# Tail of the fused attention and FFN kernel: last output tile split into two column halves, with the closing work on all engines reordered around it

A Trainium2 kernel in raw Bass, reviewed for correctness before it was run.

## The reference

~~~python
import numpy as np
import jax
import jax.numpy as jnp
def _softmax(x, axis=-1):
    return jax.nn.softmax(x, axis=axis)
def _gelu(x):
    return jax.nn.gelu(x, approximate=True)
def _silu(x):
    return jax.nn.silu(x)
def _sigmoid(x):
    return jax.nn.sigmoid(x)
def _layernorm(x, axis=-1, eps=1e-05):
    m = jnp.mean(x, axis=axis, keepdims=True)
    v = jnp.var(x, axis=axis, keepdims=True)
    return (x - m) / jnp.sqrt(v + eps)
def _scatter_add(tgt, idx, src, axis=0):
    return tgt.at[idx].add(src)
def _segment_sum(src, seg, n):
    return jax.ops.segment_sum(src, seg, n)
kernel_name = 'mk_recurrent_d1_jaxref_r4_6f8e87'
def setup_inputs(seed: int=0):
    np.random.seed(seed)
    _w = jnp.asarray
    def _L0_attn_setup():
        import jax, jax.numpy as jnp
        import numpy as np
        B, N, H = (1, 1024, 512)
        NH, HD = (16, H // 16)
        WINDOW = 1024
        EPS = 1e-06
        THETA = 10000.0
        NEG = -1e+30
        def rmsnorm(x, w):
            var = jnp.mean(jnp.square(x.astype(jnp.float32)), axis=-1, keepdims=True)
            return (x * jax.lax.rsqrt(var + EPS)).astype(w.dtype) * w
        def rotate_half(x):
            x1, x2 = (x[..., :x.shape[-1] // 2], x[..., x.shape[-1] // 2:])
            return jnp.concatenate((-x2, x1), axis=-1)
        key = jax.random.key(seed)
        k1, k2, k3 = jax.random.split(key, 3)
        x = jax.random.normal(k1, (B, N, H), dtype=jnp.float32)
        w_qkv = jax.random.normal(k2, (H, 3 * H), dtype=jnp.float32) * (1.0 / np.sqrt(H))
        w_out = jax.random.normal(k3, (H, H), dtype=jnp.float32) * (1.0 / np.sqrt(H))
        q_gamma = jnp.ones((HD,), dtype=jnp.float32)
        k_gamma = jnp.ones((HD,), dtype=jnp.float32)
        return {'x': x, 'w_qkv': w_qkv, 'w_out': w_out, 'q_gamma': q_gamma, 'k_gamma': k_gamma}
    _L0_attn_in = _L0_attn_setup()
    def _L0_ffn_setup():
        import jax, jax.numpy as jnp
        import numpy as np
        DIM = 512
        HID = 1408
        ZERO_POINT = 128.0
        def _qlinear(x, wq, scale):
            W = (wq.astype(jnp.float32) - ZERO_POINT) * scale[:, None]
            return jnp.einsum('bsd,hd->bsh', x, W)
        key = jax.random.key(seed)
        ks = jax.random.split(key, 7)
        B, S = (4, 512)
        sg = jax.random.uniform(ks[1], (HID,)) * (0.02 / np.sqrt(DIM)) + 0.0001
        su = jax.random.uniform(ks[3], (HID,)) * (0.02 / np.sqrt(DIM)) + 0.0001
        sd = jax.random.uniform(ks[5], (DIM,)) * (0.02 / np.sqrt(HID)) + 0.0001
        return {'x': jax.random.normal(ks[0], (B, S, DIM), dtype=jnp.float32), 'wq_gate': jax.random.randint(ks[2], (HID, DIM), 0, 64, dtype=jnp.int32), 's_gate': sg, 'wq_up': jax.random.randint(ks[4], (HID, DIM), 0, 64, dtype=jnp.int32), 's_up': su, 'wq_down': jax.random.randint(ks[6], (DIM, HID), 0, 64, dtype=jnp.int32), 's_down': sd}
    _L0_ffn_in = _L0_ffn_setup()
    _d = {'L0_attn_x': _L0_attn_in['x'], 'L0_attn_w_qkv': _L0_attn_in['w_qkv'], 'L0_attn_w_out': _L0_attn_in['w_out'], 'L0_attn_q_gamma': _L0_attn_in['q_gamma'], 'L0_attn_k_gamma': _L0_attn_in['k_gamma'], 'L0_ffn_wq_gate': _L0_ffn_in['wq_gate'], 'L0_ffn_s_gate': _L0_ffn_in['s_gate'], 'L0_ffn_wq_up': _L0_ffn_in['wq_up'], 'L0_ffn_s_up': _L0_ffn_in['s_up'], 'L0_ffn_wq_down': _L0_ffn_in['wq_down'], 'L0_ffn_s_down': _L0_ffn_in['s_down']}
    _x0 = _d['L0_attn_x']
    _d['L0_attn_x'] = jax.random.normal(jax.random.fold_in(jax.random.key(seed), 1), (4, 512, 512), dtype=_x0.dtype)
    del _x0
    return _d
def reference(L0_attn_x, L0_attn_w_qkv, L0_attn_w_out, L0_attn_q_gamma, L0_attn_k_gamma, L0_ffn_wq_gate, L0_ffn_s_gate, L0_ffn_wq_up, L0_ffn_s_up, L0_ffn_wq_down, L0_ffn_s_down):
    def _L0_attn_ref(x, w_qkv, w_out, q_gamma, k_gamma):
        import jax, jax.numpy as jnp
        import numpy as np
        B, N, H = (1, 1024, 512)
        NH, HD = (16, H // 16)
        WINDOW = 1024
        EPS = 1e-06
        THETA = 10000.0
        NEG = -1e+30
        def rmsnorm(x, w):
            var = jnp.mean(jnp.square(x.astype(jnp.float32)), axis=-1, keepdims=True)
            return (x * jax.lax.rsqrt(var + EPS)).astype(w.dtype) * w
        def rotate_half(x):
            x1, x2 = (x[..., :x.shape[-1] // 2], x[..., x.shape[-1] // 2:])
            return jnp.concatenate((-x2, x1), axis=-1)
        b, n, _ = x.shape
        qkv = jnp.einsum('bnh,hm->bnm', x, w_qkv)
        q, k, v = jnp.split(qkv, 3, axis=-1)
        q = q.reshape(b, n, NH, HD).transpose(0, 2, 1, 3)
        k = k.reshape(b, n, NH, HD).transpose(0, 2, 1, 3)
        v = v.reshape(b, n, NH, HD).transpose(0, 2, 1, 3)
        q = rmsnorm(q, q_gamma)
        k = rmsnorm(k, k_gamma)
        inv_freq = 1.0 / THETA ** (jnp.arange(0, HD, 2, dtype=jnp.float32) / HD)
        t = jnp.arange(n, dtype=jnp.float32)
        freqs = t[:, None] * inv_freq[None, :]
        emb = jnp.concatenate((freqs, freqs), axis=-1)
        cos = jnp.cos(emb)[None, None, :, :]
        sin = jnp.sin(emb)[None, None, :, :]
        q = q * cos + rotate_half(q) * sin
        k = k * cos + rotate_half(k) * sin
        kv_len = k.shape[-2]
        q_idx = jnp.arange(n)[:, None] + (kv_len - n)
        k_idx = jnp.arange(kv_len)[None, :]
        mask = (q_idx >= k_idx) & (q_idx - k_idx <= WINDOW)
        scores = jnp.einsum('bhqd,bhkd->bhqk', q, k) / np.sqrt(HD)
        scores = jnp.where(mask[None, None, :, :], scores, NEG)
        attn = jax.nn.softmax(scores, axis=-1)
        out = jnp.einsum('bhqk,bhkd->bhqd', attn, v)
        out = out.transpose(0, 2, 1, 3).reshape(b, n, H)
        return jnp.einsum('bnh,hm->bnm', out, w_out)
    def _L0_ffn_ref(x, wq_gate, s_gate, wq_up, s_up, wq_down, s_down):
        import jax, jax.numpy as jnp
        import numpy as np
        DIM = 512
        HID = 1408
        ZERO_POINT = 128.0
        def _qlinear(x, wq, scale):
            W = (wq.astype(jnp.float32) - ZERO_POINT) * scale[:, None]
            return jnp.einsum('bsd,hd->bsh', x, W)
        gate = _qlinear(x, wq_gate, s_gate)
        gate = jax.nn.silu(gate)
        up = _qlinear(x, wq_up, s_up)
        return _qlinear(gate * up, wq_down, s_down)
    x = L0_attn_x
    xn = _layernorm(x, axis=-1)
    s = _L0_attn_ref(xn, L0_attn_w_qkv, L0_attn_w_out, L0_attn_q_gamma, L0_attn_k_gamma)
    g = _silu(_L0_ffn_ref(xn, L0_ffn_wq_gate, L0_ffn_s_gate, L0_ffn_wq_up, L0_ffn_s_up, L0_ffn_wq_down, L0_ffn_s_down))
    x = x + s * g
    return x
_drawn_inputs = setup_inputs
def setup_inputs(seed=0):
    import zlib
    import numpy as np
    out = dict(_drawn_inputs(seed))
    spreads = {'L0_attn_q_gamma': (1.0, 0.6), 'L0_attn_k_gamma': (1.0, 0.6)}
    factors = {'L0_attn_w_qkv': 8.0,
     'L0_attn_w_out': 8.0,
     'L0_ffn_s_gate': 8.0,
     'L0_ffn_s_up': 8.0,
     'L0_ffn_s_down': 8.0}
    for name, (base, spread) in spreads.items():
        noise = np.random.default_rng([zlib.crc32(name.encode()), seed]).standard_normal(out[name].shape)
        drawn = base * np.exp(spread * noise) if base else spread * noise
        out[name] = jnp.asarray(drawn.astype(out[name].dtype))
    for name, factor in factors.items():
        out[name] = (out[name] * factor).astype(out[name].dtype)
    return out
~~~

## The kernel before

This version passed the check below.

Parts that the change does not touch are left out, as marked.

~~~python
from contextlib import ExitStack
import numpy as np
import concourse.bass as bass
from concourse import mybir
ALU = mybir.AluOpType
ACT = mybir.ActivationFunctionType
AX = mybir.AxisListType
F32 = mybir.dt.float32
F32R = mybir.dt.float32r
BF16 = mybir.dt.bfloat16
I32 = mybir.dt.int32
B, N, H = 4, 512, 512
NH = 16
HD = H // NH
P = 128
TB = N // P
KT = H // P
G = 4
HG = NH // G
GC = HG * HD
HID = 1408
MT = HID // P
LN_EPS, RMS_EPS, THETA, NEG, ZERO = 1e-5, 1e-6, 10000.0, -1e30, 128.0
SCALE = 1.0 / float(np.sqrt(HD))
VW = 2 * HD + 1
KS = 3 * HD
VR = 3
ST_OPS = [[(0, 0, 512)], [(1, 0, 384), (3, 384, 128)], [(2, 0, 256)]]
TURN = ()
SM_OPS = [[(0, 1, 2, 3)], [(0, 1), (2, 3)], [(0,), (1,), (2,), (3,)], [(0,), (1,), TURN, (2,), (3,)]]
SM_BASE = [sum(len(o) for o in SM_OPS[:t]) for t in range(TB)]
SM_UNIT = sum(len(o) for o in SM_OPS)
NOP = len(ST_OPS)
ST_W = [sum(o[2] for o in ops) for ops in ST_OPS]
ST_AT = [sum(ST_W[:e]) for e in range(NOP)]
UO = HG * NOP
RING = 4
AT_XR, AT_CG, AT_KST, AT_MX, AT_GU = (v // 4 for v in (65536, 131456, 164704, 193568, 210016))
WG = 2 * KT * 3 * GC
NW = 2 * P
HALVES = 2 * MT
FIRST = (-3, -5, -5, -5)
PER_BEAT = ((2, 2, 2, 2, 2, 2, 2, 2, 2, 2, 1, 1),) + ((1, 2, 2, 2, 2, 2, 2, 2, 2, 1, 1, 1, 1, 1),) * 3
CHUNKS = ((0, 4), (4, 8), (8, MT))
NC = len(CHUNKS)
# ... lines 46 to 54 left out
def build(nc, x, w_qkv, w_out, q_gamma, k_gamma, w_gu, s_gate, s_up, w_down, s_down,
          cos_tab, sin_tab, ident, mask_w, s_dram, rd_dram, wg_dram, hf_dram, out):
    top = ExitStack()
    with top:
        def sem(name):
            return top.enter_context(nc.semaphore(name))
        def tiles(stack):
            def sb(name, shape, dt=F32):
                return stack.enter_context(nc.sbuf_tensor(name, shape, dt))
            return sb
        psum = [top.enter_context(nc.psum_tensor(f"bank{n}", [P, 512], F32)) for n in range(8)]
        QKV_PS, GU_PS, X_PS, W_PS, ST_PS, PV_PS = psum[0], psum[1], psum[2:4], psum[4], psum[5:7], psum[7]
        DN_PS, LATE_PS = psum[0:4], psum[4:8]
# ... lines 68 to 191 left out
        LAST = B * G - 1
        SPLIT_AT = (-8, -6, -5, -4, -3)
        LOAD_WD = {45 + m: m for m in range(MT)}
        LOAD_HF = {53: (0,), 54: (1,), 55: (2,), 57: (3,), 58: (4,), 59: (5,),
                   61: (6,), 62: (7,), 63: (8,), 64: (9, 10, 11)}
        SPLIT_HF = {54: (0,), 55: (1,), 56: (2,), 59: (3,), 60: (4,), 61: (5,), 64: (6, 7)}
        DOWN_AT = {57: ((0, 0, 4),), 58: ((0, 4, 8),), 59: ((0, 8, MT), (1, 0, 3)), 60: ((1, 3, 8),),
                   61: ((1, 8, MT), (2, 0, 4)), 62: ((2, 4, 8),), 63: ((2, 8, MT),)}
        LATE_SPLIT = {0: (8,), 1: (9,), 2: (10,), 3: (11,)}
        for b in range(2, B):
            LATE_SPLIT.update({4 * (b - 1) + t: tuple(2 * NC * b + v for v in part)
                               for t, part in ((1, (0, 1, 2)), (2, (3, 4)), (3, (5,)))})
        def halves(c):
            for b in range(B):
                rel = c - 16 * b - FIRST[b]
                if 0 <= rel < len(PER_BEAT[b]):
                    first = HALVES * b + sum(PER_BEAT[b][:rel])
                    return list(range(first, first + PER_BEAT[b][rel]))
            return []
        def half_at(c, index):
            found = halves(c)[index:index + 1]
            return found[0] if found else None
        def there(index, count):
            return not isinstance(index, int) or 0 <= index < count
        SM_A, SM_B, SM_C = [(0,), (0,), (0,), (0, 1)], [(), (1,), (1,), (3,)], [(), (), (2, 3), (4,)]
        SM_T = [(), (), (), (2,)]
        NB = B * G * TB
        def at(c, first):
            d, t = divmod(c - first, 16)
            return (d, t) if t < TB else (0, None)
        def xt_at(c):
            if c < 0:
                return [(0, c + 7)] if 0 <= c + 7 < TB else []
            b, k = c // 16 + 1, c % 16 - 9
            return [(b, 2 * k), (b, 2 * k + 1)] if k in (0, 1) and b < B else []
        def xt_bank(b, t):
            return GU_PS if b and t % 2 else W_PS
        def ln_at(r, c):
            if isinstance(r, int) and r == 0 and c < TB - 8:
                return 0, c + 8
            b, t = r + 1 + c // 16, c % 16 - 4
            t = t if 0 <= t < TB else None
            return (b, t) if there(b, B) else (b, None)
        def sm_count(r, c):
            return SM_UNIT * 4 * r + SM_UNIT * (c // 4) + SM_BASE[c % 4]
        def int_at(q):
            a = q % 2
            return pf[:, a * N:(a + 1) * N] if q < 6 else stage[:, (2 + a) * N:(3 + a) * N]
        def load_x(eng, b, t):
            eng.dma_start(xr[:, t, :], x[b, t * P:(t + 1) * P, :]
                          if isinstance(b, int) else
                          x[bass.ds(b, 1), t * P:(t + 1) * P, :].rearrange("o p d -> (o p) d")
                          ).then_inc(x_in[t], 16)
        @block.sync
        def _(sp):
            def load_w(g):
                cols = slice(g * KT * 3 * GC, (g + 1) * KT * 3 * GC)
                sp.dma_start(stage[:, cols], w_qkv[:, cols]).then_inc(w_in[g], 16)
            load_x(sp, 0, 0)
            load_w(0)
# ... lines 252 to 263 left out
            sp.dma_start(sgu[:, 1, :], s_up).then_inc(sc_in, 16)
            sp.dma_start(sdb[:], s_down.to_broadcast([P, H])).then_inc(sd_in, 16)
            def int_load(q):
                wait(sp, wgc_ok, q - 1)
# ... lines 268 to 307 left out
            def den_out(i):
                wait(sp, rd_ok, i)
                sp.dma_start(den16[:], oraw[2 * HD:VW, :, :].rearrange("o h (a n) -> o (h a) n", n=HG * TB)
                             ).then_inc(d_in, 16)
            def den_in(i):
                sp.wait_ge(rd_ok, i + 1)
                sp.dma_start(rd_dram[0:1, :].rearrange("o (p n) -> (o p) n", n=HG * TB),
# ... lines 315 to 328 left out
            def s_store(b, t):
                sp.wait_ge(s_ev, 4 * b + t + 1)
                dst = s_dram[b, t * P:(t + 1) * P, :] if isinstance(b, int) else \
                    s_dram[bass.ds(b, 1), t * P:(t + 1) * P, :].rearrange("o p d -> (o p) d")
                sp.dma_start(dst, s_sb[:, t % 2, :]).then_inc(s_out[t % 2], 16)
            def beat(r, c):
# ... lines 335 to 358 left out
                if k == 1 and there((c - 5) // 4, B * G):
                    den_in((c - 5) // 4)
                next_load(half_at(c, 0))
                hidden_store(half_at(c, 0))
                if k == 1 and there((c - 5) // 4, B * G):
                    den_back((c - 5) // 4)
                if c in LOAD_WD:
                    m = LOAD_WD[c]
                    sp.wait_ge(qkv_full, 52 if m < 6 else 56)
                    load_wd(m)
                for v in LOAD_HF.get(c, ()):
                    if v < 2 * NC:
                        sp.wait_ge(qkv_full, 60 if v < NC else NB)
                    else:
                        sp.wait_ge(tk_full, NB)
                        sp.wait_ge(st_full, NOP * 60)
                    for a in range(2):
                        sp.wait_ge(hf_out[a], 16 * ((MT * (v // (2 * NC) + 1) + 1 - a) // 2))
                    load_hf(v)
            run_beats(sp, beat)
            def load_xs(b, t):
                rows = slice(t * P, (t + 1) * P)
                for a, src in ((0, x), (1, s_dram)):
                    v = src[b, rows, :] if isinstance(b, int) else \
                        src[bass.ds(b, 1), rows, :].rearrange("o p d -> (o p) d")
                    sp.dma_start(xs[:, t, a, :], v).then_inc(xs_in[t], 16)
            def store(b, t):
                sp.wait_ge(res_ok, 4 * b + t + 1)
                v = out[b, t * P:(t + 1) * P, :] if isinstance(b, int) else \
                    out[bass.ds(b, 1), t * P:(t + 1) * P, :].rearrange("o p d -> (o p) d")
                sp.dma_start(v, res[:, t % 2, :]).then_inc(r_out[t % 2], 16)
            sp.wait_ge(pv_ok, NOP * NB)
            for a in range(2):
                sp.wait_ge(s_out[a], 16 * (2 * (B - 1) + 1))
            load_xs(0, 0)
            load_xs(0, 1)
            den_in(LAST)
            den_back(LAST)
            load_xs(0, 2)
            load_xs(0, 3)
            for n in range(B * TB):
                b, t = divmod(n, TB)
                if t == 0 and 0 < b < B - 1:
                    sp.wait_ge(dn_full, 4 * b)
                    for v in range(2 * NC):
                        load_hf(2 * NC * (b + 1) + v)
                if TB + 1 < n <= 2 * TB + 1:
                    s_store(B - 1, n - TB - 2)
                if n:
                    store(*divmod(n - 1, TB))
                    if n - 1 + TB < B * TB:
                        nb, nt = divmod(n - 1 + TB, TB)
                        if nb == B - 1:
                            wait(sp, s_out[nt % 2], 16 * (2 * (B - 1) + nt // 2 + 2))
                        load_xs(nb, nt)
            store(B - 1, TB - 1)
            for n in range(2):
                sp.wait_ge(r_out[n], 16 * 2 * B)
        @block.gpsimd
        def _(pool):
            pool.memset(kst[KS:KS + 1, :, :, :].bitcast(F32), 1.0).then_inc(ones_ok, 1)
            pool.wait_ge(ones_ok, 1)
            pool.memset(half[:], -0.5).then_inc(ones_ok, 1)
            pool.memset(sq[:, :, :, HD:HD + 1], HD * RMS_EPS).then_inc(ones_ok, 1)
            pool.memset(va[:, :, :, :, 2 * HD:VW].bitcast(F32), 1.0).then_inc(ones_ok, 1)
            pool.wait_ge(ones_ok, 4)
            def tables():
                pool.wait_ge(c_in, 16 * 5)
                for a in range(2):
                    for t in range(TB):
                        pool.tensor_tensor(cg[:, t, a, :], ctab[:, t, :], gam[:, a, :], ALU.mult).then_inc(tab_ok, 1)
                        for lo, hi in ((0, HD // 2), (HD // 2, 0)):
                            pool.tensor_tensor(sg[:, t, a, lo:lo + HD // 2], stab[:, t, lo:lo + HD // 2],
                                               gam[:, a, hi:hi + HD // 2], ALU.mult).then_inc(tab_ok, 1)
                pool.wait_ge(tab_ok, 2 * TB * 3)
            def gate_scales():
                pool.wait_ge(sc_in, 32)
                pool.tensor_scalar(hsc[:, 0, :], sgu[:, 0, :], 0.5, None, ALU.mult).then_inc(sc_ok, 1)
                pool.wait_ge(sc_ok, 1)
                pool.tensor_tensor(hsc[:, 1, :], hsc[:, 0, :], sgu[:, 1, :], ALU.mult).then_inc(sc_ok, 1)
            def rstd_block(b, t):
                n = 4 * b + t
# ... lines 441 to 445 left out
            def rope(n, s, t):
# ... lines 447 to 449 left out
                pool.tensor_tensor(ra[:, 0], qn[:, s], cg[:, t].rearrange("p a (o d) -> p a o d", o=1).to_broadcast(
                    [P, 2, HG, HD]), ALU.mult)
                for lo, hi in ((0, hh), (hh, 0)):
                    op = pool.tensor_tensor(
                        rb[:, 0, :, :, lo:lo + hh], qn[:, s, :, :, hi:hi + hh],
                        sg[:, t, :, lo:lo + hh].rearrange("p a (o d) -> p a o d", o=1).to_broadcast(
                            [P, 2, HG, hh]), ALU.mult)
                op.then_inc(rope_ok, 1)
            def keep_past(j, e):
# ... lines 459 to 464 left out
            def out_sum(i):
                wait(pool, og_in, 16 * 2 * HG * (i + 1))
                wait(pool, onl_ok, i)
                pool.tensor_tensor(on[:], oh[:], ol[:], ALU.add).then_inc(os_ok, 1)
            def norm(i):
                pool.wait_ge(os_ok, i + 1)
                wait(pool, rb_in, 16 * (i + 1))
                pool.tensor_tensor(on[:], on[:], rdb[:], ALU.mult).then_inc(on_ok, 1)
            def beat(r, c):
                j, k = 16 * r + c, c % 4
# ... lines 475 to 479 left out
                    rope(j + 6, (c + 6) % 2, (c + 6) % 4)
                if there(j, NB):
                    keep_past(j, 1)
                b, t = ln_at(r, c)
                if t is not None:
                    rstd_block(b, t)
                if c == -7:
                    tables()
                if c == -4:
                    gate_scales()
                if k == 1 and there(4 * r + (c - 5) // 4, B * G):
                    out_sum(4 * r + (c - 5) // 4)
                if k == 3 and there(4 * r + (c - 7) // 4, B * G):
                    norm(4 * r + (c - 7) // 4)
                if there(j, NB):
                    keep_past(j, 2)
            run_beats(pool, beat)
            out_sum(LAST)
            norm(LAST)
        @block.scalar
        def _(act):
            def split_w(g):
                act.wait_ge(w_in[g], 16)
                if g < G:
                    act.activation(wq[:, g, 0].rearrange("p k n -> p (k n)"),
                                   stage[:, g * KT * 3 * GC:(g + 1) * KT * 3 * GC], ACT.Copy).then_inc(w_hi, 1)
                else:
                    act.activation(wo_h[:].rearrange("p k n -> p (k n)"), stage[:, G * KT * 3 * GC:],
                                   ACT.Copy).then_inc(w_hi, 1)
# ... lines 509 to 563 left out
            def s_evac(b, t, bank=W_PS):
                n = 4 * b + t
                act.wait_ge(wo_full, n + 1)
                wait(act, s_out[t % 2], 16 * (2 * b + t // 2 + 1))
                act.activation(s_sb[:, t % 2, :], bank[:], ACT.Copy).then_inc(s_ev, 1)
            def gate(qq):
                if qq is None or qq % 2:
                    return
                n = qq // 2
                wait(act, sc_ok, 1)
# ... lines 574 to 577 left out
            def high(v):
                b, a, (m0, m1) = v // (2 * NC), v // NC % 2, CHUNKS[v % NC]
                if v == NC:
                    act.wait_ge(gu_full, HALVES * B)
                    act.wait_ge(qkv_full, NB)
                if v == 2 * NC:
                    act.wait_ge(st_full, NOP * NB)
                if v == 3 * NC:
                    act.wait_ge(pv_ok, NOP * NB)
                if b > 1 and v % (2 * NC) == 0:
                    act.wait_ge(dn_full, 4 * (b - 1))
                s = 2 * (b % 2) + a
                act.wait_ge(hf_in[v % (2 * NC)], 16 * (b + 1))
                act.activation(ht_h[s][:, m0:m1, :], hf_raw[s][:, m0:m1, :], ACT.Copy).then_inc(hh_ok, 1)
            def outer(b, t):
                n = 4 * b + t
                act.wait_ge(y_ok, n + 1)
                wait(act, sgx_ok, n - 1)
                act.activation(gt[:, t % 2, :], yt[:, t % 2, :], ACT.Silu).then_inc(g_ok, 1)
            def beat(r, c):
                j, k = 16 * r + c, c % 4
                attend, turned = there(j, NB), there(j + 5, NB)
                if c == 0 and isinstance(r, int) and r == 0:
                    act.wait_ge(w_lo, G + 1)
                d_s, t_s = at(c, 20)
                s_on = t_s is not None and there(r + d_s, B)
                def q_out():
                    if turned:
                        q_evac(j + 5, (c + 5) // 4 % 2, (c + 5) % 4)
                def o_out():
                    if there(j - 1, NB):
# ... lines 609 to 623 left out
                if k == 0 and (c - 8) // 4 % 4 != G - 1 and there(4 * r + (c - 8) // 4, B * G):
                    o_high(4 * r + (c - 8) // 4, (c - 8) // 4 % 4)
                if isinstance(r, int) and r == 0 and -6 <= c <= -3:
                    split_w(c + 7)
                o_out()
# ... lines 629 to 641 left out
                    o_high(4 * r + (c - 7) // 4, G - 1)
                for v in SPLIT_HF.get(c, ()):
                    high(v)
            act.sem_inc(s_out[0], 16)
            act.sem_inc(s_out[1], 16)
            split_w(0)
            run_beats(act, beat)
            for n in range(B * TB):
                b, t = divmod(n, TB)
                for v in LATE_SPLIT.get(n, ()):
                    high(v)
                outer(b, t)
                if n == 3:
                    o_high(LAST, G - 1)
                if TB < n <= 2 * TB:
                    s_evac(B - 1, n - TB - 1, LATE_PS[n - TB - 1])
        @block.vector
        def _(dve):
            def split_w(g):
                dve.wait_ge(w_hi, g + 1)
                if g < G:
                    dve.tensor_tensor(wq[:, g, 1].rearrange("p k n -> p (k n)"),
                                      stage[:, g * KT * 3 * GC:(g + 1) * KT * 3 * GC],
                                      wq[:, g, 0].rearrange("p k n -> p (k n)").bitcast(F32),
                                      ALU.subtract).then_inc(w_lo, 1)
                else:
                    dve.tensor_tensor(wo_l[:].rearrange("p k n -> p (k n)"), stage[:, G * KT * 3 * GC:],
                                      wo_h[:].rearrange("p k n -> p (k n)").bitcast(F32),
                                      ALU.subtract).then_inc(w_lo, 1)
            def ln_stats(b, t):
# ... lines 672 to 678 left out
                dve.wait_ge(ln_a, n + 1)
                dve.tensor_scalar(ve[:, s, 0:1], mv[:, s, 1:2], LN_EPS, None, ALU.add).then_inc(ln_v, 1)
            def ln_apply(b, t):
                n = 4 * b + t
                s = t % 2
                dve.wait_ge(ln_r, n + 1)
                dve.tensor_scalar(xr[:, t, :], xr[:, t, :], mv[:, s, 0:1], rstd[:, s, 0:1],
                                  ALU.subtract, ALU.mult).then_inc(xn_ok, 1)
            def xt_low(b, t):
                n = 4 * b + t
                dve.wait_ge(xt_hi, n + 1)
                cols = slice(t * P, (t + 1) * P)
                dve.tensor_tensor(xnt_l[:, :, cols], xt_bank(b, t)[:].rearrange("p (k n) -> p k n", k=KT),
                                  xnt_h[:, :, cols].bitcast(F32), ALU.subtract).then_inc(xt_lo, 1)
            def squares(n, s):
                dve.wait_ge(sq_ok, n + 1)
                wait(dve, rr_ok, n - 1)
                dve.tensor_reduce(ss[:, s, :], sq[:, s], AX.X, ALU.add).then_inc(ss_ok, 1)
            def v_low(n, v, t):
                dve.wait_ge(vh_ok, n + 1)
# ... lines 699 to 701 left out
            def unit_rms(n, s):
                dve.wait_ge(rr_ok, n + 1)
                wait(dve, rope_ok, n - 1)
                dve.tensor_tensor(qn[:, s].rearrange("p a h d -> p (a h) d"),
                                  QKV_PS[:, 0:2 * GC].rearrange("p (h d) -> p h d", d=HD),
                                  rr[:, s, :].rearrange("p (h o) -> p h o", o=1).to_broadcast([P, 2 * HG, HD]),
                                  ALU.mult).then_inc(qn_ok, 1)
            def rope_sum(n, s):
                dve.wait_ge(rope_ok, n + 1)
                wait(dve, tl_ok, n - 1)
                wait(dve, th_ok, n - 1)
                dve.tensor_tensor(qp[:, s, :], ra[:, 0].rearrange("p a h d -> p (a h d)"),
                                  rb[:, 0].rearrange("p a h d -> p (a h d)"), ALU.add).then_inc(qp_ok, 1)
            def t_low(n, s):
                dve.wait_ge(th_ok, n + 1)
# ... lines 717 to 723 left out
            def maxima(r, c, ops):
                qb, w = c % 4, (c % 4 + 1) * P
                for o in ops:
# ... lines 727 to 733 left out
                    if heads == TURN:
                        wait(dve, m0_in, 16 * (4 * r + c // 4))
                        dve.tensor_scalar(mrow0[:], bank[0:TB, 0:P], -1.0, None, ALU.mult).then_inc(sm_ok, 1)
                        continue
                    if qb == 0 and o == 0:
# ... lines 739 to 753 left out
            def gated(qq):
# ... lines 755 to 759 left out
                if qq % 2 == 0:
                    dve.scalar_tensor_tensor(g2[:, n % 2, :], g2[:, n % 2, :], 1.0, GU_PS[:],
                                             ALU.add, ALU.mult).then_inc(ga_ok, 1)
                else:
                    wait(dve, sc_ok, 2)
                    dve.wait_ge(ga_ok, n + 1)
                    dve.scalar_tensor_tensor(g2[:, n % 2, :], GU_PS[:], hsc[:, 1, m:m + 1], g2[:, n % 2, :],
                                             ALU.mult, ALU.mult).then_inc(hf_ok, 1)
            def gu_weights(qq):
                if qq is None or qq >= HALVES:
# ... lines 770 to 774 left out
                dve.tensor_scalar(wgu[:, s].rearrange("p k n -> p (k n)"), int_at(qq).bitcast(I32),
                                  -ZERO, None, ALU.add).then_inc(wgc_ok, 1)
            def wd_weights(m):
                dve.wait_ge(wd_in[m], 16)
                dve.tensor_scalar(wd[:, m, :], wd_raw[:, m, :], -ZERO, None, ALU.add).then_inc(wd_ok, 1)
            def low(v):
                s, (m0, m1) = 2 * (v // (2 * NC) % 2) + v // NC % 2, CHUNKS[v % NC]
                dve.wait_ge(hh_ok, v + 1)
                dve.tensor_tensor(ht_l[s][:, m0:m1, :], hf_raw[s][:, m0:m1, :],
                                  ht_h[s][:, m0:m1, :].bitcast(F32), ALU.subtract).then_inc(hl_ok, 1)
            def beat(r, c):
                j, k = 16 * r + c, c % 4
# ... lines 787 to 812 left out
                if mxs:
                    maxima(r, c + 4, SM_B[k])
                if isinstance(r, int) and r == 0 and c == -8:
                    dve.wait_ge(id_in, 16)
                    dve.tensor_copy(idr[:], idf[:]).then_inc(idr_ok, 1)
# ... lines 818 to 834 left out
                    p_low(j, 2)
                if t is not None:
                    ln_apply(b, t)
                if isinstance(r, int) and r == 0 and c in SPLIT_AT:
                    split_w(SPLIT_AT.index(c))
                gu_weights(half_at(c + 1, 0))
                gu_weights(half_at(c + 1, 1))
                if c - 1 in LOAD_WD:
                    wd_weights(LOAD_WD[c - 1])
                for v in SPLIT_HF.get(c, ()):
                    low(v)
            run_beats(dve, beat)
            def scaled(b, t):
                n = 4 * b + t
                dve.wait_ge(dn_full, n + 1)
                wait(dve, g_ok, n - 1)
                dve.tensor_tensor(yt[:, t % 2, :], DN_PS[t][:], sdb[:], ALU.mult).then_inc(y_ok, 1)
            def finish(b, t):
                n = 4 * b + t
                s = t % 2
                dve.wait_ge(g_ok, n + 1)
                wait(dve, xs_in[t], 32 * (b + 1))
                wait(dve, r_out[s], 16 * (2 * b + t // 2))
                dve.tensor_tensor(res[:, s, :], gt[:, s, :], xs[:, t, 1, :], ALU.mult).then_inc(sgx_ok, 1)
                dve.wait_ge(sgx_ok, n + 1)
                dve.tensor_tensor(res[:, s, :], res[:, s, :], xs[:, t, 0, :], ALU.add).then_inc(res_ok, 1)
            dve.wait_ge(sd_in, 16)
            recip(LAST)
            for n in range(B * TB):
                b, t = divmod(n, TB)
                for v in LATE_SPLIT.get(n, ()):
                    low(v)
                scaled(b, t)
                if n:
                    finish(*divmod(n - 1, TB))
                if n == 3:
                    o_low(LAST, G - 1)
            finish(B - 1, TB - 1)
        @block.tensor
        def _(pe):
            pe.wait_ge(id_in, 16)
            def xn_turn(n_, b, t):
                n = 4 * b + t
                pe.wait_ge(xn_ok, n + 1)
                if b and t % 2:
                    wait(pe, hf_ok, MT * b)
                    wait(pe, xt_lo, n - 1)
                else:
                    wait(pe, xt_lo, n - 1 if b else n)
                    wait(pe, tk_ev, n_ + 1)
                for k in range(KT):
                    op = pe.transpose(xt_bank(b, t)[:, k * P:(k + 1) * P], xr[:, t, k * P:(k + 1) * P], idf[:])
                op.then_inc(xt_full, 1)
            def project(r, c, half_):
                n, g, t, s = 16 * r + c, c // 4 % 4, c % 4, c % 2
                if half_ == 0:
                    if g == 0:
                        b = r + c // 16
                        pe.wait_ge(xt_hi, 4 * b + t + 1)
                        pe.wait_ge(xt_lo, 4 * b + t + 1)
                    if isinstance(n, int) and n < 16:
                        pe.wait_ge(w_lo, g + 1)
                    wait(pe, sq_ok, n)
# ... lines 898 to 907 left out
            def turn(r, c, a):
                n, s = 16 * r + c, c % 2
                pe.wait_ge(tl_ok, n + 1)
                wait(pe, tq_ev if a else tk_ev, n + a)
                for h in range(HG):
                    op = pe.transpose(W_PS[0:KS, h * P:(h + 1) * P].bitcast(F32R),
                                      tt[:, s, h, 3 * a:3 * a + 3, :].rearrange("p c d -> p (c d)"), idr[:])
                op.then_inc((tq_full, tk_full)[a], 1)
            def scores_t(r, c, e):
                n, par, h = NOP * (16 * r + c) + e, c // 4 % 2, c % 4
                if h < 2 and e == 0:
                    wait(pe, m_in if h else m0_in, 16 * (4 * r + c // 4 + 1))
                wait(pe, p_ok, n - 1)
                bank = ST_PS[(NOP * c + e) % 2]
# ... lines 922 to 956 left out
            def max_turn(r, c):
                wait(pe, sm_ok, sm_count(r, c + 1))
                wait(pe, tk_ev, min(16 * r + c + 2, NB) if isinstance(r, int) else 16 * r + c + 2)
                pe.transpose(W_PS[0:(HG - 1) * TB, 0:P], mx[:, TB:], idf[:]).then_inc(mt_full, 1)
            def out_proj(b, t, part, bank=W_PS):
                if t == 0 and part != 1:
                    wait(pe, onl_ok if part else onh_ok, 4 * b + 4)
                todo = [(o_, w_, g) for o_, w_ in ((on_h, wo_h), (on_h, wo_l), (on_l, wo_h)) for g in range(G)]
                m = len(todo) // 3
                for a, (o_, w_, g) in list(enumerate(todo))[part * m:part * m + m]:
                    op = pe.matmul(bank[:], o_[:, g, t * P:(t + 1) * P], w_[:, g, :],
                                   start=(a == 0), stop=(a == len(todo) - 1))
                if part == 2:
                    op.then_inc(wo_full, 1)
            def gate_half(qq):
                if qq is None:
                    return
                b, q = divmod(qq, HALVES)
                s, n = qq % RING, qq // 2
# ... lines 976 to 978 left out
                if b == 0:
                    pe.wait_ge(wgc_ok, q + 1)
                else:
                    wait(pe, wg_in[s], 16 * len([v for v in range(HALVES, qq + 1) if v % RING == s]))
                if q % 2:
                    pe.wait_ge(ga_ok, n + 1)
                else:
                    wait(pe, hf_ok, n)
                todo = [(x_, k) for x_ in (xnt_h, xnt_l) for k in range(KT)]
                for a, (x_, k) in enumerate(todo):
                    op = pe.matmul(GU_PS[:], wgu[:, s, k, :], x_[:, k, :],
                                   start=(a == 0), stop=(a == len(todo) - 1))
                op.then_inc(gu_full, 1)
            def down(b, t, m0=0, m1=MT):
                n = 4 * b + t
                wait(pe, y_ok, n - 3)
                if n == 0 and m0 == 0:
                    pe.wait_ge(sq_ok, NB)
                    pe.wait_ge(vh_ok, NB)
                    pe.wait_ge(vl_ok, NB)
                    pe.wait_ge(qn_ok, NB)
                if n == 1:
                    pe.wait_ge(hf_ok, MT * B)
                if n == 2:
                    pe.wait_ge(sm_ok, SM_UNIT * B * G)
                for m in range(m0, m1):
                    if n == 0:
                        pe.wait_ge(wd_ok, m + 1)
                    if t % 2 == 0 and m % 4 == 0:
                        pe.wait_ge(hl_ok, 2 * NC * b + NC * (t // 2) + m // 4 + 1)
                    s, cols = 2 * (b % 2) + t // 2, slice(t % 2 * P, t % 2 * P + P)
                    pe.matmul(DN_PS[t][:], ht_h[s][:, m, cols], wd[:, m, :], start=(m == 0), stop=False)
                    op = pe.matmul(DN_PS[t][:], ht_l[s][:, m, cols], wd[:, m, :], start=False, stop=(m == MT - 1))
                if m1 == MT:
                    op.then_inc(dn_full, 1)
            def beat(r, c):
                j, k = 16 * r + c, c % 4
                if isinstance(r, int) and r == 0 and c == -6:
                    pe.wait_ge(idr_ok, 1)
                if isinstance(r, int) and r == 0 and c == -4:
                    pe.wait_ge(c_in, 16 * 5)
                    pe.wait_ge(ones_ok, 4)
                attend, mxs, proj = there(j, NB), there(j + 4, NB), there(j + 7, NB)
                turned, before = there(j + 5, NB), there(j - 1, NB)
                d_o, t_o = at(c, 20)
                xts = xt_at(c)
                early = isinstance(r, int) and r == 0 and c < 0
                def turn_q():
                    if turned:
                        w_free()
                        if t_o is not None and there(r + d_o, B):
                            pe.wait_ge(s_ev, 4 * (r + d_o) + t_o + 1)
                        for b, t in xts[:1]:
                            pe.wait_ge(xt_lo, 4 * b + t + 1)
                        turn(r, c + 5, 0)
                def turn_k():
                    if turned:
                        turn(r, c + 5, 1)
                def w_bank(part):
                    if t_o is not None and there(r + d_o, B):
                        if part == 0:
                            w_free()
                            wait(pe, tk_ev, min(j + 5, NB) if isinstance(j, int) else j + 5)
                        out_proj(r + d_o, t_o, part)
                    if part == 0 and early:
                        for b, t in xts:
                            xn_turn(j + 4, b, t)
# ... lines 1046 to 1052 left out
                    scores_t(r, c, 0)
                if not early and xts:
                    w_free()
                    for b, t in xts:
                        xn_turn(j + 4, b, t)
                if attend:
                    scores_t(r, c, 1)
                if k == 0 and c >= 0 and there(j + 3, NB):
                    max_turn(r, c + 3)
                banks(SM_A)
                w_bank(0)
                if before:
                    p_v(r, c - 1, 1)
                    p_v(r, c - 1, 2)
                gate_half(half_at(c, 0))
                banks(SM_T)
                if t_o is not None or xts:
                    banks(SM_B)
                w_bank(1)
                if t_o is not None:
                    if attend:
                        scores_t(r, c, 2)
                    w_bank(2)
                    if proj:
                        project(r, c + 7, 0)
                turn_q()
# ... lines 1079 to 1088 left out
                if proj:
                    project(r, c + 7, 1)
                if t_o is not None:
                    turn_k()
                gate_half(half_at(c, 1))
                for t, m0, m1 in DOWN_AT.get(c, ()):
                    down(0, t, m0, m1)
                if attend:
                    p_v(r, c, 0)
            run_beats(pe, beat)
            for n in range(len({t for parts in DOWN_AT.values() for t, _, _ in parts}), B * TB):
                b, t = divmod(n, TB)
                down(b, t)
                if TB < n <= 2 * TB:
                    late = n - TB - 1
                    if late == 0:
                        wait(pe, tk_ev, NB)
                        wait(pe, mt_ok, B * G)
                    if late == 1:
                        pe.wait_ge(p_ok, NOP * NB)
                    if late == 3:
                        pe.wait_ge(o_ev, NB)
                    for part in range(3):
                        out_proj(B - 1, late, part, LATE_PS[late])
def kernel(L0_attn_x, L0_attn_w_qkv, L0_attn_w_out, L0_attn_q_gamma, L0_attn_k_gamma,
           L0_ffn_wq_gate, L0_ffn_s_gate, L0_ffn_wq_up, L0_ffn_s_up, L0_ffn_wq_down, L0_ffn_s_down):
    import ml_dtypes
    import concourse.bacc as bacc
    from concourse.bass_utils import run_bass_kernel_spmd
    def ar(a):
        return np.asarray(a)
    inv = (1.0 / np.float32(THETA) ** (np.arange(0, HD, 2, dtype=np.float32) / np.float32(HD))).astype(np.float32)
    ang = np.arange(N, dtype=np.float32)[:, None] * inv[None, :]
    ang = np.concatenate([ang, ang], -1)
    sign = np.where(np.arange(HD) < HD // 2, -1.0, 1.0)
    root = np.sqrt(float(HD))
    cos_tab = (np.cos(ang.astype(np.float64)) * root).astype(np.float32)
# ... lines 1126 to 1146 left out
    }
    nc = bacc.Bacc("TRN2", target_bir_lowering=False, num_devices=1, dynamic_dma_scratch_size=1024)
    d = {k: nc.dram_tensor(k, a.shape, mybir.dt.from_np(a.dtype), kind="ExternalInput").ap()
         for k, a in arrays.items()}
    s_dram = nc.dram_tensor("s_dram", (B, N, H), F32, kind="Internal").ap()
    rd_dram = nc.dram_tensor("rd_dram", (1, HG * N), F32, kind="Internal").ap()
    wg_dram = nc.dram_tensor("wg_dram", (HALVES, P, KT * P), F32, kind="Internal").ap()
    hf_dram = nc.dram_tensor("hf_dram", (B, MT, P, N), F32, kind="Internal").ap()
    out = nc.dram_tensor("out", (B, N, H), F32, kind="ExternalOutput").ap()
# ... lines 1156 to 1161 left out
~~~

## The change

The change shortens the end of the kernel. The last output tile is computed, gated, finished and stored in two 256-column halves, so that matmul, Silu, vector work and store overlap; the second half accumulates in a bank that the last output projection has already released. Two thirds of `down(0, 3)` move into beat 64 to fill PE time around the last `p_v` steps. The last softmax-denominator round trip, `norm(LAST - 1)` and `o_high(LAST, G - 1)` are also reordered to shorten the critical chain.

~~~diff
--- before.py
+++ after.py
@@ -225,8 +225,12 @@
             b, k = c // 16 + 1, c % 16 - 9
             return [(b, 2 * k), (b, 2 * k + 1)] if k in (0, 1) and b < B else []
         def xt_bank(b, t):
             return GU_PS if b and t % 2 else W_PS
+        def columns(b, t, part=0):
+            return slice(part * NW, part * NW + NW) if 4 * b + t == B * TB - 1 else slice(0, H)
+        def down_bank(t, part=0):
+            return LATE_PS[0] if part else DN_PS[t]
         def ln_at(r, c):
             if isinstance(r, int) and r == 0 and c < TB - 8:
                 return 0, c + 8
             b, t = r + 1 + c // 16, c % 16 - 4
@@ -381,22 +385,20 @@
                 for a, src in ((0, x), (1, s_dram)):
                     v = src[b, rows, :] if isinstance(b, int) else \
                         src[bass.ds(b, 1), rows, :].rearrange("o p d -> (o p) d")
                     sp.dma_start(xs[:, t, a, :], v).then_inc(xs_in[t], 16)
-            def store(b, t):
-                sp.wait_ge(res_ok, 4 * b + t + 1)
-                v = out[b, t * P:(t + 1) * P, :] if isinstance(b, int) else \
-                    out[bass.ds(b, 1), t * P:(t + 1) * P, :].rearrange("o p d -> (o p) d")
-                sp.dma_start(v, res[:, t % 2, :]).then_inc(r_out[t % 2], 16)
+            def store(b, t, part=0):
+                cols = columns(b, t, part)
+                sp.wait_ge(res_ok, 4 * b + t + part + 1)
+                sp.dma_start(out[b, t * P:(t + 1) * P, cols], res[:, t % 2, cols]).then_inc(r_out[t % 2], 16)
             sp.wait_ge(pv_ok, NOP * NB)
             for a in range(2):
                 sp.wait_ge(s_out[a], 16 * (2 * (B - 1) + 1))
+            den_in(LAST)
             load_xs(0, 0)
-            load_xs(0, 1)
-            den_in(LAST)
             den_back(LAST)
-            load_xs(0, 2)
-            load_xs(0, 3)
+            for t in range(1, TB):
+                load_xs(0, t)
             for n in range(B * TB):
                 b, t = divmod(n, TB)
                 if t == 0 and 0 < b < B - 1:
                     sp.wait_ge(dn_full, 4 * b)
@@ -411,10 +413,11 @@
                         if nb == B - 1:
                             wait(sp, s_out[nt % 2], 16 * (2 * (B - 1) + nt // 2 + 2))
                         load_xs(nb, nt)
             store(B - 1, TB - 1)
+            store(B - 1, TB - 1, 1)
             for n in range(2):
-                sp.wait_ge(r_out[n], 16 * 2 * B)
+                sp.wait_ge(r_out[n], 16 * (2 * B + n))
         @block.gpsimd
         def _(pool):
             pool.memset(kst[KS:KS + 1, :, :, :].bitcast(F32), 1.0).then_inc(ones_ok, 1)
             pool.wait_ge(ones_ok, 1)
@@ -488,12 +491,14 @@
                 if c == -4:
                     gate_scales()
                 if k == 1 and there(4 * r + (c - 5) // 4, B * G):
                     out_sum(4 * r + (c - 5) // 4)
-                if k == 3 and there(4 * r + (c - 7) // 4, B * G):
+                if k == 3 and there(4 * r + (c - 7) // 4, B * G) and c != NB - 1:
                     norm(4 * r + (c - 7) // 4)
                 if there(j, NB):
                     keep_past(j, 2)
+                if c == NB - 1:
+                    norm(LAST - 1)
             run_beats(pool, beat)
             out_sum(LAST)
             norm(LAST)
         @block.scalar
@@ -588,13 +593,13 @@
                     act.wait_ge(dn_full, 4 * (b - 1))
                 s = 2 * (b % 2) + a
                 act.wait_ge(hf_in[v % (2 * NC)], 16 * (b + 1))
                 act.activation(ht_h[s][:, m0:m1, :], hf_raw[s][:, m0:m1, :], ACT.Copy).then_inc(hh_ok, 1)
-            def outer(b, t):
-                n = 4 * b + t
+            def outer(b, t, part=0):
+                n, cols = 4 * b + t + part, columns(b, t, part)
                 act.wait_ge(y_ok, n + 1)
-                wait(act, sgx_ok, n - 1)
-                act.activation(gt[:, t % 2, :], yt[:, t % 2, :], ACT.Silu).then_inc(g_ok, 1)
+                wait(act, sgx_ok, n - 1 - part)
+                act.activation(gt[:, t % 2, cols], yt[:, t % 2, cols], ACT.Silu).then_inc(g_ok, 1)
             def beat(r, c):
                 j, k = 16 * r + c, c % 4
                 attend, turned = there(j, NB), there(j + 5, NB)
                 if c == 0 and isinstance(r, int) and r == 0:
@@ -650,12 +655,13 @@
                 b, t = divmod(n, TB)
                 for v in LATE_SPLIT.get(n, ()):
                     high(v)
                 outer(b, t)
-                if n == 3:
+                if n == 2:
                     o_high(LAST, G - 1)
                 if TB < n <= 2 * TB:
                     s_evac(B - 1, n - TB - 1, LATE_PS[n - TB - 1])
+            outer(B - 1, TB - 1, 1)
         @block.vector
         def _(dve):
             def split_w(g):
                 dve.wait_ge(w_hi, g + 1)
@@ -843,22 +849,22 @@
                     wd_weights(LOAD_WD[c - 1])
                 for v in SPLIT_HF.get(c, ()):
                     low(v)
             run_beats(dve, beat)
-            def scaled(b, t):
-                n = 4 * b + t
+            def scaled(b, t, part=0):
+                n, cols = 4 * b + t + part, columns(b, t, part)
                 dve.wait_ge(dn_full, n + 1)
-                wait(dve, g_ok, n - 1)
-                dve.tensor_tensor(yt[:, t % 2, :], DN_PS[t][:], sdb[:], ALU.mult).then_inc(y_ok, 1)
-            def finish(b, t):
-                n = 4 * b + t
+                wait(dve, g_ok, n - 1 - part)
+                dve.tensor_tensor(yt[:, t % 2, cols], down_bank(t, part)[:, cols], sdb[:, cols], ALU.mult).then_inc(y_ok, 1)
+            def finish(b, t, part=0):
+                n, cols = 4 * b + t + part, columns(b, t, part)
                 s = t % 2
                 dve.wait_ge(g_ok, n + 1)
                 wait(dve, xs_in[t], 32 * (b + 1))
                 wait(dve, r_out[s], 16 * (2 * b + t // 2))
-                dve.tensor_tensor(res[:, s, :], gt[:, s, :], xs[:, t, 1, :], ALU.mult).then_inc(sgx_ok, 1)
+                dve.tensor_tensor(res[:, s, cols], gt[:, s, cols], xs[:, t, 1, cols], ALU.mult).then_inc(sgx_ok, 1)
                 dve.wait_ge(sgx_ok, n + 1)
-                dve.tensor_tensor(res[:, s, :], res[:, s, :], xs[:, t, 0, :], ALU.add).then_inc(res_ok, 1)
+                dve.tensor_tensor(res[:, s, cols], res[:, s, cols], xs[:, t, 0, cols], ALU.add).then_inc(res_ok, 1)
             dve.wait_ge(sd_in, 16)
             recip(LAST)
             for n in range(B * TB):
                 b, t = divmod(n, TB)
@@ -868,9 +874,11 @@
                 if n:
                     finish(*divmod(n - 1, TB))
                 if n == 3:
                     o_low(LAST, G - 1)
+            scaled(B - 1, TB - 1, 1)
             finish(B - 1, TB - 1)
+            finish(B - 1, TB - 1, 1)
         @block.tensor
         def _(pe):
             pe.wait_ge(id_in, 16)
             def xn_turn(n_, b, t):
@@ -988,11 +996,13 @@
                 for a, (x_, k) in enumerate(todo):
                     op = pe.matmul(GU_PS[:], wgu[:, s, k, :], x_[:, k, :],
                                    start=(a == 0), stop=(a == len(todo) - 1))
                 op.then_inc(gu_full, 1)
-            def down(b, t, m0=0, m1=MT):
-                n = 4 * b + t
+            def down(b, t, m0=0, m1=MT, part=0):
+                n, out_ = 4 * b + t, columns(b, t, part)
                 wait(pe, y_ok, n - 3)
+                if part:
+                    pe.wait_ge(s_ev, 4 * (B - 1) + 1)
                 if n == 0 and m0 == 0:
                     pe.wait_ge(sq_ok, NB)
                     pe.wait_ge(vh_ok, NB)
                     pe.wait_ge(vl_ok, NB)
@@ -1006,10 +1016,10 @@
                         pe.wait_ge(wd_ok, m + 1)
                     if t % 2 == 0 and m % 4 == 0:
                         pe.wait_ge(hl_ok, 2 * NC * b + NC * (t // 2) + m // 4 + 1)
                     s, cols = 2 * (b % 2) + t // 2, slice(t % 2 * P, t % 2 * P + P)
-                    pe.matmul(DN_PS[t][:], ht_h[s][:, m, cols], wd[:, m, :], start=(m == 0), stop=False)
-                    op = pe.matmul(DN_PS[t][:], ht_l[s][:, m, cols], wd[:, m, :], start=False, stop=(m == MT - 1))
+                    pe.matmul(down_bank(t, part)[:, out_], ht_h[s][:, m, cols], wd[:, m, out_], start=(m == 0), stop=False)
+                    op = pe.matmul(down_bank(t, part)[:, out_], ht_l[s][:, m, cols], wd[:, m, out_], start=False, stop=(m == MT - 1))
                 if m1 == MT:
                     op.then_inc(dn_full, 1)
             def beat(r, c):
                 j, k = 16 * r + c, c % 4
@@ -1061,9 +1071,13 @@
                     max_turn(r, c + 3)
                 banks(SM_A)
                 w_bank(0)
                 if before:
+                    if c == NB:
+                        down(0, 3, 0, 4)
                     p_v(r, c - 1, 1)
+                    if c == NB:
+                        down(0, 3, 4, 8)
                     p_v(r, c - 1, 2)
                 gate_half(half_at(c, 0))
                 banks(SM_T)
                 if t_o is not None or xts:
@@ -1097,9 +1111,9 @@
                     p_v(r, c, 0)
             run_beats(pe, beat)
             for n in range(len({t for parts in DOWN_AT.values() for t, _, _ in parts}), B * TB):
                 b, t = divmod(n, TB)
-                down(b, t)
+                down(b, t, 8 if n == 3 else 0)
                 if TB < n <= 2 * TB:
                     late = n - TB - 1
                     if late == 0:
                         wait(pe, tk_ev, NB)
@@ -1109,8 +1123,9 @@
                     if late == 3:
                         pe.wait_ge(o_ev, NB)
                     for part in range(3):
                         out_proj(B - 1, late, part, LATE_PS[late])
+            down(B - 1, TB - 1, part=1)
 def kernel(L0_attn_x, L0_attn_w_qkv, L0_attn_w_out, L0_attn_q_gamma, L0_attn_k_gamma,
            L0_ffn_wq_gate, L0_ffn_s_gate, L0_ffn_wq_up, L0_ffn_s_up, L0_ffn_wq_down, L0_ffn_s_down):
     import ml_dtypes
     import concourse.bacc as bacc
~~~

## The check

The check is the build for the chip, then a run in the instruction-level simulator with its race detector on. The run must end, and the outputs must be finite and agree with the reference within bounds. The ways it can end:

A. it passes
B. a data race: two accesses to the same memory (SBUF, PSUM or DRAM) that nothing orders, a PSUM bank conflict among them
C. a semaphore race: a wait that different increments can meet, or an increment or clear that is not ordered with a wait and can change what the wait sees
D. deadlock or hang: instructions wait on each other for ever, whether the build finds the cycle, the simulator stops, or the run times out
E. NaN or inf turns up in an output or on the way
F. wrong values: finite, but they differ from the reference by more than the check allows
G. a read of memory that was never written or still holds another tile's data, or an access out of bounds
H. the build refuses the kernel: no space, an operand or instruction that the hardware rules do not allow, or a check of the builder such as low-precision accumulation
I. the chip stops the program with an error

## The review, before the run

Beats run with r = 0. The tables keyed by absolute `c` and the tail starting at `out_sum(LAST)` put the last beat at c = 64, so `c == NB` and `c == NB - 1` each fire once.

**Second-half bank.** `down_bank(t, 1)` is `LATE_PS[0]`, which is psum[4], also `W_PS`. Its last earlier user is `out_proj(3, 0)` at n = 5, which ACT evacuates in `s_evac(3, 0)`, the 13th `s_ev` increment. PE waits `s_ev >= 4*(B-1)+1 = 13` before writing. DVE reads the bank only after `dn_full >= 17`. Part 0 stays in psum[3], protected by `y_ok >= 12` (`scaled` of n = 11). DVE reads one bank while PE writes the other, so there is no collision, and `start` clears no open group.

**Counts for the last tile.**
- `dn_full`, `y_ok`, `g_ok`, `sgx_ok` and `res_ok` each get 17 increments. Part 1 uses n = 16 and waits for 17.
- The slot-reuse waits use `n - 1 - part` = 14 for both halves. That is tile 13, the previous user of slot 1 in `yt` and `gt`.
- `finish` needs `r_out[1] >= 112`. Seven odd stores (n = 1 to 13) give exactly that, for both halves.
- The second such wait may run while the part 0 store is in flight. DVE has already observed those seven stores, so no other increment can stand in for them.
- The final waits are 128 for eight even stores and 144 for nine odd ones. Both last stores must land in full.

**Disjoint halves.** ACT, DVE and the store touch columns 0:256 and 256:512 of slot 1 in `yt`, `gt` and `res`. The two stores interleave by row in `out` but share no byte.

**`down(0, 3)` in beat 64.**
- psum[3] is `X_PS[1]`. `down(0, 2, ...)` at c = 61 to 63 has already waited `sm_ok >= 12*16`, and no maxima remain because j + 4 exceeds 63.
- Odd t waits on no `hl_ok`, but `down(0, 2, 8, MT)` at c = 63 waited for 6, covering all three chunks of slot 1. `wd_ok` was fully waited for at n = 0.
- Chunks 0–4, 4–8 and 8–11 run in order, with start at m = 0 and stop at m = 10. `dn_full` rises once, as the fourth increment.
- Interleaved `p_v` matmuls use psum[7], another bank. `high(12)` waits `dn_full >= 4` before slots 0 and 1 are rewritten.

**`norm(14)` after `keep_past(63, 2)`.** That step needs scores and exponentials of beat 63. The visible consumer, `o_high(14)` on ACT, is in beat 64: `(64-8)//4 = 14`. At c = 63 the other `o_high` form would name group 14, which is not a G-1 group. No cycle follows, and the `on_ok` order is unchanged. This deserves the least trust, because the bodies of `keep_past` and part of the ACT and DVE beats are not shown.

**`o_high(15)` at n = 2.** It needs `norm(15)`, which needs `den_back(15)`, `den_in(15)` and `recip(15)`. `recip(LAST)` runs before DVE's tail loop. SP's `den_in`, `load_xs(0, 0)` and `den_back` wait on nothing from ACT's n = 3. DVE stalls in `low(11)` until ACT reaches `high(11)`, but `norm(15)` does not need that.

**SP reorder.** The first two `load_xs` move later or stay after the same `pv_ok` and `s_out` waits, so no reuse guard is lost. `den_in` keeps its `rd_ok >= 16` wait. Beats already place other DMAs between `den_in` and `den_back`. `finish(1)` gets `xs_in[1]` later, without a cycle.

**Shapes and numerics.** The matmul has 256 fp32 output columns at offset 0 or 1024 bytes, inside one bank. `wd`, `sdb`, `xs` and the output share the same column slice. Accumulation order per element is unchanged, and every element read has been written.

Chances: A 0.90, B 0.03, C 0.015, D 0.03, E 0.003, F 0.01, G 0.005, H 0.005, I 0.002.

Forecast: A

## The result

The version passed the check. It also gave the right result on a Trainium2 chip.

## An earlier try

An earlier version of this change failed with a data race:

~~~text
PsumBankConflict: PSUM bank conflict (core 0): DVE READ(bank3) and the earlier PE WRITE(bank3) both use PSUM bank 3, partitions 0-31, and nothing orders them: the earlier instruction is PE instruction #3668 and engine DVE is only synchronized with PE instructions through #3648. Two engines may not access one 2048-byte PSUM bank within the same 32-partition quadrant at the same time, reads included and whether or not their bytes overlap (here partitions 0-127 on PE and 0-127 on DVE): the bank is one single-ported RAM per partition and the hardware does not arbitrate. On trn2 the NEFF runs to completion and NRT reports TRAINIUM_NC_ERROR_TYPE_PSUM_COLLISION (NRT_EXEC_COMPLETED_WITH_ERR, code 1004), a colliding read can return corrupted data and a colliding Activation or DVE write is mostly dropped; measured for every pairing of a PE write, an Activation read or write and a DVE read or write in one block, clean across quadrants and across banks. Order the two with a semaphore wait, or put them on different banks. (neuron-cc's scheduler fences such pairs, in a pass concourse does not run; Tile serializes the accesses to each PSUM bank.)
[cut]
~~~

From that version to this one:

~~~diff
--- before.py
+++ after.py
@@ -222,18 +222,20 @@
         def xt_at(c):
             if c < 0:
                 return [(0, c + 7)] if 0 <= c + 7 < TB else []
             b, k = c // 16 + 1, c % 16 - 9
             return [(b, 2 * k), (b, 2 * k + 1)] if k in (0, 1) and b < B else []
         def xt_bank(b, t):
             return GU_PS if b and t % 2 else W_PS
         def columns(b, t, part=0):
             return slice(part * NW, part * NW + NW) if 4 * b + t == B * TB - 1 else slice(0, H)
+        def down_bank(t, part=0):
+            return LATE_PS[0] if part else DN_PS[t]
         def ln_at(r, c):
             if isinstance(r, int) and r == 0 and c < TB - 8:
                 return 0, c + 8
             b, t = r + 1 + c // 16, c % 16 - 4
             t = t if 0 <= t < TB else None
             return (b, t) if there(b, B) else (b, None)
         def sm_count(r, c):
             return SM_UNIT * 4 * r + SM_UNIT * (c // 4) + SM_BASE[c % 4]
         def int_at(q):
@@ -846,19 +848,19 @@
                 if c - 1 in LOAD_WD:
                     wd_weights(LOAD_WD[c - 1])
                 for v in SPLIT_HF.get(c, ()):
                     low(v)
             run_beats(dve, beat)
             def scaled(b, t, part=0):
                 n, cols = 4 * b + t + part, columns(b, t, part)
                 dve.wait_ge(dn_full, n + 1)
                 wait(dve, g_ok, n - 1 - part)
-                dve.tensor_tensor(yt[:, t % 2, cols], DN_PS[t][:, cols], sdb[:, cols], ALU.mult).then_inc(y_ok, 1)
+                dve.tensor_tensor(yt[:, t % 2, cols], down_bank(t, part)[:, cols], sdb[:, cols], ALU.mult).then_inc(y_ok, 1)
             def finish(b, t, part=0):
                 n, cols = 4 * b + t + part, columns(b, t, part)
                 s = t % 2
                 dve.wait_ge(g_ok, n + 1)
                 wait(dve, xs_in[t], 32 * (b + 1))
                 wait(dve, r_out[s], 16 * (2 * b + t // 2))
                 dve.tensor_tensor(res[:, s, cols], gt[:, s, cols], xs[:, t, 1, cols], ALU.mult).then_inc(sgx_ok, 1)
                 dve.wait_ge(sgx_ok, n + 1)
                 dve.tensor_tensor(res[:, s, cols], res[:, s, cols], xs[:, t, 0, cols], ALU.add).then_inc(res_ok, 1)
@@ -992,35 +994,37 @@
                     wait(pe, hf_ok, n)
                 todo = [(x_, k) for x_ in (xnt_h, xnt_l) for k in range(KT)]
                 for a, (x_, k) in enumerate(todo):
                     op = pe.matmul(GU_PS[:], wgu[:, s, k, :], x_[:, k, :],
                                    start=(a == 0), stop=(a == len(todo) - 1))
                 op.then_inc(gu_full, 1)
             def down(b, t, m0=0, m1=MT, part=0):
                 n, out_ = 4 * b + t, columns(b, t, part)
                 wait(pe, y_ok, n - 3)
+                if part:
+                    pe.wait_ge(s_ev, 4 * (B - 1) + 1)
                 if n == 0 and m0 == 0:
                     pe.wait_ge(sq_ok, NB)
                     pe.wait_ge(vh_ok, NB)
                     pe.wait_ge(vl_ok, NB)
                     pe.wait_ge(qn_ok, NB)
                 if n == 1:
                     pe.wait_ge(hf_ok, MT * B)
                 if n == 2:
                     pe.wait_ge(sm_ok, SM_UNIT * B * G)
                 for m in range(m0, m1):
                     if n == 0:
                         pe.wait_ge(wd_ok, m + 1)
                     if t % 2 == 0 and m % 4 == 0:
                         pe.wait_ge(hl_ok, 2 * NC * b + NC * (t // 2) + m // 4 + 1)
                     s, cols = 2 * (b % 2) + t // 2, slice(t % 2 * P, t % 2 * P + P)
-                    pe.matmul(DN_PS[t][:, out_], ht_h[s][:, m, cols], wd[:, m, out_], start=(m == 0), stop=False)
-                    op = pe.matmul(DN_PS[t][:, out_], ht_l[s][:, m, cols], wd[:, m, out_], start=False, stop=(m == MT - 1))
+                    pe.matmul(down_bank(t, part)[:, out_], ht_h[s][:, m, cols], wd[:, m, out_], start=(m == 0), stop=False)
+                    op = pe.matmul(down_bank(t, part)[:, out_], ht_l[s][:, m, cols], wd[:, m, out_], start=False, stop=(m == MT - 1))
                 if m1 == MT:
                     op.then_inc(dn_full, 1)
             def beat(r, c):
                 j, k = 16 * r + c, c % 4
                 if isinstance(r, int) and r == 0 and c == -6:
                     pe.wait_ge(idr_ok, 1)
                 if isinstance(r, int) and r == 0 and c == -4:
                     pe.wait_ge(c_in, 16 * 5)
                     pe.wait_ge(ones_ok, 4)
~~~

## Why

**The two halves of the last tile.** PE runs `down(B - 1, TB - 1)` into `DN_PS[3]`, bank 3, and its `dn_full` increment is the 16th. That lets DVE run the first `scaled`, which reads bank 3. PE goes straight on to `down(B - 1, TB - 1, part=1)`. Its `wait(pe, y_ok, n - 3)` asks for 12 and so does not wait for that read. Without a further wait the halves therefore need different banks, and `return LATE_PS[0] if part else DN_PS[t]` puts the second in bank 4.

The earlier try decides this point. There both halves used `DN_PS[t]`, and the tool reported `DVE READ(bank3) and the earlier PE WRITE(bank3) both use PSUM bank 3`. Disjoint columns, 0:256 and 256:512, did not help, because the rule covers a bank and quadrant "whether or not their bytes overlap". The Trainium skill's page "PSUM — Partial Sum Buffer" says the same.

**Bank 4 before its new use.** It last held `out_proj(3, 0)`, issued by PE at tail trip n = 5 and copied out by `s_evac` at ACT's trip n = 5. Batches 0 to 2 give 12 `s_ev` increments, so `pe.wait_ge(s_ev, 4 * (B - 1) + 1)`, which is 13, waits for that copy.

By the count this order also follows from other waits. `y_ok >= 12` needs `scaled` of tile 11, which waits for `g_ok >= 10`, and ACT issues that tenth Silu after the copy. The wait states the order directly. The fix changed bank and wait together, so no run shows whether the wait alone was needed (not run).

**Counts with a 17th part.** `dn_full`, `y_ok`, `g_ok`, `sgx_ok` and `res_ok` each rise 17 times, and part 1 waits for 17 through `4 * b + t + part`. The reuse waits `n - 1 - part` give 14 for both halves, which is tile 13, the previous user of slot 1.

Slot 1 has nine stores, so the final wait `16 * (2 * B + n)` is 144 for it and 128 for slot 0. Keeping the old `16 * 2 * B` would have let SP finish on 128 with part of the last stores unaccounted for (not run). `finish` needs `r_out[1] >= 112`, seven stores, and the first half's `finish` already meets that before any later store is issued.

**`down(0, 3)` inside beat 64.** Chunks 0–4 and 4–8 run in the beat, and the tail finishes with `down(b, t, 8 if n == 3 else 0)`. Start falls on m = 0 only, stop on m = 10 only, and `dn_full` rises once. Without the 8, the tail would restart at m = 0 and repeat the work.

Odd t has no `hl_ok` wait, but `down(0, 2, 8, MT)` in beat 63 already waited for 6, covering the three chunks of that half. The `sm_ok` wait at n = 2 came before it and frees bank 3. The `p_v` calls between the chunks appear to write `PV_PS`, bank 7, going by the name; the body of `p_v` is left out.

**Reordered round trip.** `o_high(LAST, G - 1)` at ACT's n = 2 needs `norm(LAST)`. That needs SP's `den_in` and `den_back`, and `den_in` needs `recip(LAST)`, which DVE issues before its tail loop. None of these visibly waits for ACT's later trips, and the passing run shows that no cycle closed. `norm(LAST - 1)` moves only behind `keep_past(j, 2)` in the same beat.

**What is not settled.** The bodies of `keep_past`, `p_v`, `o_high`, `recip` and `run_beats` are left out. For them the pass is the evidence, not a line. No run isolates the SP reorder or the beat-64 move.

## On a chip

With this version the simulator's race detector reported no unordered accesses of DVE and PE to one PSUM bank; the PSUM skill page says that on the chip such a collision ends with status 1004 and can corrupt reads. Here the result states that the version also gave the right result on a Trainium2 chip, and by the code the two halves sit in banks 3 and 4. Nothing shown gives the number of chip runs or any timing.

## The review in hindsight

The forecast was right. The step that decided it was "DVE reads one bank while PE writes the other, so there is no collision", together with the count that put `s_evac(3, 0)` at the 13th `s_ev`. The earlier try failed at exactly that place, with both halves in bank 3.

The counts for `r_out` (112, 128 and 144) and the reuse waits of 14 for both halves were worked out with numbers and hold.

One point went unsaid, though the step was right. The review treated `s_ev >= 13` as the guard of bank 4 without noting that `y_ok >= 12`, through `g_ok >= 10` and ACT's program order, already places the copy before the second half.

It named `norm(14)` behind `keep_past` as least trusted because that body is left out. That was fair; the one failing run shown here failed on the bank choice.

## What to carry to other kernels

When one output tile is split so that its parts overlap on two engines, check that the parts sit in different PSUM banks or different 32-partition quadrants, or that the second writer waits for the first reader; disjoint columns of one bank and quadrant are not enough. Check what the writer's existing wait really covers: a wait that protects the previous tile need not protect a sibling part. When a borrowed bank serves the second part, find its last reader and count the semaphore value that reader raises.
